# A change to a kernel

A Trainium2 kernel in Tile for eight cores. Each change is traced through the code before it is run; then its result is given, and at the end why.

## The inputs

From the reference program:

~~~python
kernel_name = 'mk_conv_attn_hybrid_d2_conv_nhwc256_r2_eed214'
~~~

The reference program's inputs, by name, type and shape, before any split over the cores:

~~~text
x: bfloat16 [4, 48, 48, 128]
L0_conv_sin: bfloat16 [48, 48, 16]
L0_conv_cos: bfloat16 [48, 48, 16]
L0_conv_mask: bfloat16 [8, 2304, 2304]
L0_conv_Wq: bfloat16 [128, 128]
L0_conv_bq: bfloat16 [128]
L0_conv_Wk: bfloat16 [128, 128]
L0_conv_bk: bfloat16 [128]
L0_conv_Wv: bfloat16 [128, 128]
L0_conv_bv: bfloat16 [128]
L0_conv_dw_w: bfloat16 [5, 5, 1, 128]
L0_conv_dw_b: bfloat16 [128]
L0_conv_Wo: bfloat16 [128, 128]
L0_conv_bo: bfloat16 [128]
L1_attn_Wq: bfloat16 [128, 128]
L1_attn_bq: bfloat16 [128]
L1_attn_Wk: bfloat16 [128, 128]
L1_attn_bk: bfloat16 [128]
L1_attn_Wv: bfloat16 [128, 128]
L1_attn_bv: bfloat16 [128]
L1_ffn_Wr: bfloat16 [128, 8]
L1_ffn_br: bfloat16 [8]
L1_ffn_W1: bfloat16 [8, 128, 256]
L1_ffn_b1: bfloat16 [8, 256]
L1_ffn_W2: bfloat16 [8, 256, 128]
L1_ffn_b2: bfloat16 [8, 128]
L1_ffn_gamma: bfloat16 [128]
L1_ffn_beta: bfloat16 [128]
~~~

## The kernel

This version passes the check below. Parts that the changes do not touch are left out, as marked.

~~~python
import concourse.bass as bass
import concourse.tile as tile
from concourse import mybir
from concourse.masks import make_identity
DT = mybir.dt
BF = DT.bfloat16
F32 = DT.float32
AF = mybir.ActivationFunctionType
ALU = mybir.AluOpType
AX = mybir.AxisListType
GROUPS = [list(range(8))]
NT = 2304
HS = 31
RT = 62
NTL = 38
NPAD = RT * NTL
NKP = 4
NQ = 8
PIECES = [(0, 2048), (2048, 2304)]
RT0 = 2048 // RT
def input_shard_spec():
    ax = ("core_a", "core_b", "hbm")
    return {
        "x": (("core_b", "hbm"), None, None, None),
        "L0_conv_cos": ("core_a", None, None),
        "L0_conv_sin": ("core_a", None, None),
        "L0_conv_mask": (ax, None, None),
        "L0_conv_bv": (ax,),
        "L0_conv_dw_w": (None, None, None, ax),
        "L0_conv_dw_b": (ax,),
    }
def kernel(tc, ins, outs):
# ... lines 33 to 41 left out
    dram = tc.tile_pool(name="dram", bufs=1, space=bass.MemoryType.DRAM)
    dp = dram.__enter__()
    def cct(shape, dtype, name):
        return cp.tile(shape, dtype, name=name)
# ... lines 46 to 83 left out
    G = cct([128, 128], BF, "G")
    bqf = cct([128, 1], F32, "bqf")
    gcol = cct([128, 1], F32, "gcol")
    vgb = cct([128, 3, 128], F32, "vgb")
    W1 = cct([128, 8, 256], BF, "W1")
    W2 = cct([128, 8, 2, 128], BF, "W2")
# ... lines 90 to 96 left out
    sendP = dp.tile([8, 16, NT], BF, name="sendP")
    sendO = [dp.tile([8, 16, n1 - n0], BF, name=f"sendO{j}") for j, (n0, n1) in enumerate(PIECES)]
    sendL = [dp.tile([8, n1 - n0], BF, name=f"sendL{j}") for j, (n0, n1) in enumerate(PIECES)]
    tmpL = dp.tile([8, PIECES[0][1]], BF, name="tmpL")
    loopc = tc.sbuf_pool(name="loopc", bufs=1)
    lc = loopc.__enter__()
    KP = [lc.tile([128, 2, NT], BF, name=f"kp{j}") for j in range(NKP)]
    Q = [lc.tile([128, 2, 2, 32], BF, name=f"q{j}") for j in range(NQ)]
    VA = lc.tile([128, 18, 4, 32], BF, name="va")
    C = lc.tile([128, NT], BF, name="c")
    QXN = (15, NTL - 15)
    QX1 = [lc.tile([128, 2, RT * n], BF, name=f"qx{j}") for j, n in enumerate(QXN)]
    dm = lc.tile([128, 2, 32], BF, name="dm")
    mask = ins["L0_conv_mask"]
    def load_kp(t):
        for h in range(2):
            m0 = t * RT + HS * h
            r = min(HS, NT - m0)
            if r > 0:
                nc.sync.dma_start(out=KP[t % NKP][64 * h + 33:64 * h + 33 + r], in_=mask[0, m0:m0 + r, :].unsqueeze(1).to_broadcast([r, 2, NT]))
    def build_q(t):
        qj = 0 if t < QXN[0] else 1
        o = (t - QXN[0] * qj) * RT
        nc.gpsimd.tensor_mul(Q[t % NQ][:], QX1[qj][:, :, o:o + 32].unsqueeze(2).to_broadcast([128, 2, 2, 32]),
                             dm[:].unsqueeze(1).to_broadcast([128, 2, 2, 32]))
    pro = tc.sbuf_pool(name="pro", bufs=1)
    pp = pro.__enter__()
    recvK, recvQ = [dp.tile([128, 1152], BF, name=n) for n in ("recvK", "recvQ")]
    recvT = pp.tile([128, 24, 48], BF, name="recvT")
    recvV = pp.tile([128, 8, 144], BF, name="recvV")
    MS = mybir.EngineType
    with tc.sbuf_pool(name="pro2", bufs=2) as pp2, tc.psum_pool(name="props", bufs=1) as ps:
        xt = pp2.tile([128, 18, 128], BF, name="xt", bufs=1)
        sc2 = pp2.tile([128, 2, 9, 16], BF, name="sc2", bufs=1)
        wall = pp2.tile([128, 3, 128], BF, name="wall", bufs=1)
        brow = pp.tile([1, 2, 128], BF, name="brow")
        bown = pp.tile([1, 2, 16], BF, name="bown")
        dww = pp.tile([25, 16], BF, name="dww")
# ... lines 135 to 143 left out
        fl = pp.tile([128, 2, 256], BF, name="fl")
        WL = pp2.tile([128, 2, 128], BF, name="WL", bufs=1)
        br4 = pp.tile([1, 2, 128], BF, name="br4")
        BO = pp.tile([1, 2, 8, 16], BF, name="BO")
        gm = pp.tile([128, 128], F32, name="gm")
        VP = pp.tile([128, 53, 52], BF, name="VP")
        dw8 = pp.tile([25, 8, 16], BF, name="dw8")
        me = pp.tile([128, 2], F32, name="me")
        xT = pp2.tile([128, NT], BF, name="xT", bufs=1)
        xTv = xT[:].rearrange("c (p i) -> c p i", i=18)
        xn = pp2.tile([128, 1152], BF, name="xn", bufs=1)
        CS = [pp2.tile([128, 128, 9], BF, name=f"CS{k}", bufs=1) for k in range(2)]
        C = [pp.tile([128, 1152], BF, name=f"C{k}") for k in range(2)]
        VT = pp.tile([128, 1152], BF, name="VT")
        Vt = pp.tile([128, 8, 9, 16], BF, name="Vt")
        st = pp2.tile([128, 6, 6], F32, name="st", bufs=1)
        warm1 = pp.tile([1, 1], BF, name="warm1")
        warm0 = pp.tile([1, 1], F32, name="warm0")
        def rot(dst, src):
            d2 = dst.rearrange("p s (i two) -> p s i two", two=2)
            s2 = src.rearrange("p s (i two) -> p s i two", two=2)
            nc.gpsimd.tensor_scalar(d2[:, :, :, 0], s2[:, :, :, 1], -1.0, None, ALU.mult)
            nc.gpsimd.tensor_copy(d2[:, :, :, 1], s2[:, :, :, 0])
        with tc.manual_schedule(engines={MS.PE, MS.DVE, MS.Pool, MS.Activation, MS.SP}):
# ... lines 168 to 189 left out
            sc8 = [pp2.tile([128, 9, 8, 16], BF, name=f"sc8{k}", bufs=1) for k in range(2)]
            for k in range(2):
                nc.scalar.copy(sc8[k][:], sc2[:, k].unsqueeze(2).to_broadcast([128, 9, 8, 16]))
            bcol = pp.tile([128, 7], F32, name="bcol")
            def bias_columns():
                bps = ps.tile([128, 4], F32, name="bps", tag="pj1", bufs=2)
                for k in range(4):
                    src = brow if k % 2 == 0 else br4
                    nc.tensor.matmul(bps[:, k:k + 1], lhsT=src[:, k // 2, :], rhs=ones[0:1, 0:1], start=True, stop=True)
                nc.scalar.copy(bcol[:, 0:4], bps[:])
            for g in range(3):
                tp = ps.tile([128, 6, 128], BF, name="tp", tag="tp", bufs=3)
# ... lines 202 to 207 left out
            nc.vector.bn_aggr(me[:], st[:].rearrange("p a b -> p (a b)"))
            nc.vector.scalar_tensor_tensor(me[:, 1:2], me[:, 0:1], me[:, 0:1], me[:, 1:2], ALU.mult, ALU.add)
            gps = ps.tile([128, 2], F32, name="gps", tag="small")
            nc.tensor.matmul(gps[:], lhsT=gm[:], rhs=me[:], start=True, stop=True)
            dsum = pp.tile([128, 2], F32, name="dsum")
# ... lines 213 to 217 left out
            ga = pp.tile([128, 2], F32, name="ga")
            def table(k):
                for g, n in ((0, 6), (6, 3)):
                    tp = ps.tile([128, 6, 128], BF, name="tp", tag="tp", bufs=3)
                    for i in range(n):
                        nc.tensor.transpose(tp[:, i, :], sc8[k][:, g + i].rearrange("p a d -> p (a d)"), ident[:])
                    nc.scalar.copy(CS[k][:, :, g:g + n], tp[:, 0:n].rearrange("c i p -> c p i"))
            nc.vector.tensor_copy(ga[:], gps[:])
            vr = pp.tile([128, 1], F32, name="vr")
            nc.vector.scalar_tensor_tensor(vr[:], ga[:, 0:1], ga[:, 0:1], ga[:, 1:2], ALU.mult, ALU.subtract)
            rs = pp.tile([128, 1], F32, name="rs")
            nc.scalar.activation(rs[:], vr[:], AF.Sqrt, bias=eps5[:], scale=-1.0)
            table(0)
            nc.vector.reciprocal(rs[:], rs[:])
            for c in range(3):
                nc.vector.tensor_scalar(xn[:, c * 384:(c + 1) * 384], xT[:, bass.ds(half * 1152 + c * 384, 384)], ga[:, 0:1], rs[:], ALU.subtract, ALU.mult)
            table(1)
            nc.gpsimd.memset(dm[:], 0.0)
# ... lines 236 to 238 left out
            def proj(s, engs):
                for c in range(3):
                    ab = []
                    cs_ = slice(c * 384, (c + 1) * 384)
                    for r in range(2):
                        pj = ps.tile([128, 384], F32, name=f"pj{r}", tag=f"pj{r}", bufs=2)
                        nc.tensor.matmul(pj[:], lhsT=wall[:, s, :] if r == 0 else WL[:, s, :], rhs=xn[:, cs_], start=True, stop=True)
                        t = pp2.tile([128, 384], F32, name=f"ab{r}", bufs=3)
                        bc_, cs = bcol[:, 2 * s + r:2 * s + r + 1], CS[r][:].rearrange("c p i -> c (p i)")[:, cs_]
                        if s == 0 and r == 0 and c > 0:
                            nc.scalar.activation(t[:], pj[:], AF.Identity, bias=bc_)
                            nc.gpsimd.tensor_mul(t[:], t[:], cs)
                        else:
                            nc.vector.scalar_tensor_tensor(t[:], pj[:], bc_, cs, ALU.add, ALU.mult)
                        ab.append(t)
                    engs[c].tensor_add(C[s][:, cs_], ab[0][:], ab[1][:])
            kv = recvK[:].rearrange("(f q r) n -> q r f n", f=2, q=2)
            qv = recvQ[:].rearrange("(f q r) n -> q r f n", f=2, q=2)
            def spread(j):
                for h in range(2):
                    for p in range(2):
                        nc.sync.dma_start(out=KP[j][64 * h:64 * h + 32, p, :].rearrange("r (f n) -> r f n", f=2), in_=kv[p])
            a2a = "R (S c) n -> S (R c) n"
            a = RT * QXN[0]
            with tc.collective(replica_groups=GROUPS, shared_outs=[recvK[:], recvQ[:], recvV[:], recvT[:]], sems=4) as cc:
# ... lines 264 to 276 left out
                for c in range(3):
                    pj = ps.tile([128, 384], F32, name="pvt", tag="pj0", bufs=2)
                    nc.tensor.matmul(pj[:], lhsT=wall[:, 2, :], rhs=xn[:, c * 384:(c + 1) * 384], start=True, stop=True)
                    nc.scalar.copy(VT[:, c * 384:(c + 1) * 384], pj[:])
                    pv = ps.tile([128, 3, 128], F32, name="pvv", tag="pj1", bufs=2)
# ... lines 282 to 300 left out
            bps2 = ps.tile([128, 2], F32, name="bps2", tag="small")
# ... lines 302 to 316 left out
        wps = ps.tile([128, 32], BF, name="wps", tag="small")
        nc.tensor.transpose(wps[:, 0:25], dw8[:].rearrange("p a d -> p (a d)"), ident[0:25, 0:25])
        dwT = pp.tile([128, 3, 5], F32, name="dwT")
# ... lines 320 to 325 left out
        DG = pp.tile([128, 3, 5, 64], BF, name="DG")
        id2 = pp.tile([128, 64], BF, name="id2")
# ... lines 328 to 332 left out
        LPs = pp.tile([128, 1152], BF, name="LPs")
        gate = pp.tile([1, 1], BF, name="gate")
    def weight_items():
        out = []
        def ld(o, i_):
            out.append(lambda: nc.gpsimd.dma_start(out=o, in_=i_))
        for k, nm in enumerate(("L1_attn_Wq", "L1_attn_Wk", "L1_attn_Wv")):
            ld(wqk[:, k, :], ins[nm][:, :])
# ... lines 341 to 358 left out
    def lepe_items(pool):
        out = []
        for q in range(12):
            box = []
            def conv_a(q=q, box=box):
                box.append(pool.tile([128, 2, 48], F32, name="lc", tag="aux"))
                conv_part(q, box[0], range(0, 8))
            def conv_b(q=q, box=box):
                conv_part(q, box[0], range(8, 15))
                nc.scalar.activation(LPs[:, q * 96:(q + 1) * 96], box[0][:].rearrange("p a b -> p (a b)"), AF.Identity, bias=bcol[:, 6:7])
            out += [conv_a, conv_b]
        def conv_part(q, pj, ks):
            for k in ks:
                j, kx = divmod(k, 5)
                for c in range(2):
                    y0 = 24 * c + 2 * q + 2 * j
                    nc.tensor.matmul(pj[64 * c:64 * c + 64], lhsT=DG[:, j, kx, :], rhs=VP[:, y0:y0 + 2, kx:kx + 48], start=k == 0, stop=k == 14)
        def send():
            for c in range(2):
                for b in range(4):
                    nc.gpsimd.dma_start(out=sendP[b:8:4, :, c * 1152:(c + 1) * 1152].rearrange("s d n -> d s n"),
                                      in_=LPs[64 * c + 16 * b:64 * c + 16 * b + 16, :].unsqueeze(1).to_broadcast([16, 2, 1152]))
        def send2(t):
            nc.gpsimd.tensor_copy(gate[:], Q[(t - 1) % NQ][32:33, 0, 0, 0:1])
            with tc.collective(replica_groups=GROUPS, shared_outs=[LPo[:]], sems=1) as cc:
                (recv,) = cc.sems
                n = cc.remote_dma_broadcast_einops(LPo[:], sendP[:], remote_sem=recv, rearrange="R S c n -> S (R c) n")
                cc.wait_inc(recv, n, acquire=[LPo[:]])
        out += [send, send2]
        def p_wt():
            tp = pool.tile([128, 2, 128], BF, name="tpw", tag="aux")
            for k in range(2):
                nc.tensor.transpose(tp[:, k, :], wqk[:, k, :], ident[:])
            nc.vector.tensor_copy(wT[:], tp[:])
            nc.vector.tensor_copy(wT0[:], wT[:, 1, 0:1])
            nc.vector.tensor_copy(wq0[:], wT[:, 0, 0:1])
            nc.vector.tensor_scalar(wqd[:], wT[:, 0, :], wq0[:], None, ALU.subtract)
            nc.vector.tensor_scalar(wTd[:], wT[:, 1, :], wT0[:], None, ALU.subtract)
        def p_g():
            gp = pool.tile([128, 264], F32, name="gp", tag="aux")
            nc.tensor.matmul(gp[:, 0:128], lhsT=wqd[:], rhs=wTd[:], start=True, stop=True)
            nc.tensor.matmul(gp[:, 132:260], lhsT=Mx[:], rhs=wqk[:, 2, :], start=True, stop=True)
            nc.tensor.matmul(gp[:, 128:129], lhsT=brw[:, 0, :], rhs=ones[0:1, 0:1], start=True, stop=True)
            nc.vector.tensor_copy(G[:], gp[:, 0:128])
            nc.vector.tensor_copy(wvp[:], gp[:, 132:260])
            nc.vector.tensor_copy(bqf[:], gp[:, 128:129])
        def p_b():
            bp = pool.tile([128, 4, 128], F32, name="bp", tag="aux")
            nc.tensor.matmul(bp[:, 3, 0:1], lhsT=wTd[:], rhs=bqf[:], start=True, stop=True)
            for k in range(3):
                nc.tensor.matmul(bp[:, k, :], lhsT=ones[0:1, :], rhs=brw[:, k + 1, :], start=True, stop=True)
            nc.vector.tensor_copy(vgb[:], bp[:, 0:3])
            nc.vector.tensor_copy(gcol[:], bp[:, 3, 0:1])
        def p_b1():
            bp = pool.tile([128, 16], BF, name="b1p", tag="aux")
            nc.tensor.transpose(bp[:], b1r[:], ident[0:16, 0:16])
            nc.vector.tensor_copy(b1[:].rearrange("p a b -> p (a b)"), bp[:])
        return out, [p_wt, p_g, p_b, p_b1]
    def exchange(j):
        n0, n1 = PIECES[j]
        n = n1 - n0
        eng = (nc.gpsimd, nc.gpsimd) if j == 0 else (nc.sync, nc.gpsimd)
        lsrc = Osb[16:128:32, n0:n1] if j == 0 else Rsb[16:128:32, n0 - RT0 * RT:n1 - RT0 * RT]
        ldst = (tmpL if j == 0 else sendL[j])[:]
        for s in range(2):
            eng[s].dma_start(out=ldst[4 * s:4 * s + 4, :], in_=lsrc)
# ... lines 425 to 438 left out
    def own(a, g):
        return a[:, bass.ds(half * 384 + g * 768, 384)].rearrange("c (p i) -> c i p", i=3)
    with tc.sbuf_pool(name="pt", bufs=2) as ptp, tc.sbuf_pool(name="mxp", bufs=4) as mp, \
            tc.psum_pool(name="s1", bufs=2) as s1p, tc.psum_pool(name="stp", bufs=3) as stp, \
            tc.psum_pool(name="auxp", bufs=1) as auxp:
        MX, MR, P_, PV_ = {}, {}, {}, {}
        def nset(t):
            return 2 if t * RT + HS < NT else 1
        def s1_item(t, c):
            w = 512 if c < 4 else 256
            ns = nset(t)
            if c == 0:
                MX[t] = mp.tile([128, 2, 5], F32, name="mx")
            a = s1p.tile([128, 2, 512], F32, name="s1")
# ... lines 453 to 457 left out
            if c == 4:
                MR[t] = mp.tile([128, 2], BF, name="m2")
                nc.vector.reduce_max(MR[t][:, 0:ns], MX[t][:, 0:ns], axis=AX.X)
        def tr_item(t):
            ns = nset(t)
            tr = auxp.tile([2, 4, 128], F32, name="tr", tag="aux")
            nc.tensor.matmul(tr[0:ns], lhsT=MR[t][:, 0:ns], rhs=id4[:], start=True, stop=True)
            mr = mp.tile([2, 128], BF, name="mr")
            nc.scalar.copy(mr[0:ns], tr[0:ns, 0])
            for h in range(ns):
                nc.sync.dma_start(out=Q[t % NQ][64 * h + 32:64 * h + 33].rearrange("o p b n -> o (p b n)"), in_=mr[h:h + 1, :])
        def st_item(t, k):
            ns = nset(t)
            if k == 0:
                P_[t] = ptp.tile([128, 2, 18, 4, 32], BF, name="P")
            nm = 4 if k < 4 else 2
            aa = [stp.tile([128, 4, 4, 32], F32, name="st") for _ in range(ns)]
            for j in range(nm):
# ... lines 476 to 484 left out
        def pv_item(t, part):
            ns = nset(t)
            if part == 0:
                PV_[t] = auxp.tile([128, 2, 32], F32, name="pv", tag="aux")
# ... lines 489 to 500 left out
        PIECE_AT = {-(-n1 // RT) - 1: j for j, (n0, n1) in enumerate(PIECES)}
        LAG = 2
        AHEAD = 5
# ... lines 504 to 507 left out
        with tc.manual_schedule(engines={mybir.EngineType.PE, mybir.EngineType.Pool}):
            for t in range(NTL + LAG + 1):
# ... lines 510 to 513 left out
                if t == 20:
                    nc.gpsimd.tensor_copy(Mx[:], ident[:])
                    nc.gpsimd.tensor_scalar(Mx[0:1, :], ident[0:1, :], 1.0, None, ALU.subtract)
                    nc.gpsimd.tensor_copy(wr[:], wrb[:])
                    nc.gpsimd.tensor_copy(br[:], brb[:])
                    for g in range(3):
                        nc.gpsimd.tensor_copy(LPoO[:, 3 * g:3 * g + 3], own(LPo, g))
                for c in range(5):
# ... lines 522 to 525 left out
                    if c in (3, 4) and t >= 3 and lep:
                        f = lep.pop(0)
                        f(t) if f is not None and f.__name__ == 'send2' else f()
                    if (t, c) in ((NTL, 3), (NTL + 1, 2), (NTL + 1, 4), (NTL + 2, 2)):
                        prep.pop(0)()
                    if c == 1 and 1 <= t <= NTL:
                        tr_item(t - 1)
                    if c == 0:
                        pvc = (0, 0) if lep or t >= NTL else (2, 3)
                    for part in range(2):
                        if c == pvc[part] and t >= LAG + 1:
                            pv_item(t - LAG - 1, part)
    pro.__exit__(None, None, None)
    loopc.__exit__(None, None, None)
    late = tc.sbuf_pool(name="late", bufs=1)
    lp_ = late.__enter__()
    def ct(shape, dtype, name):
        return lp_.tile(shape, dtype, name=name)
    tnT = ct([128, NT], BF, "tnT")
    VB = ct([128, 18, 130], BF, "VB")
    QP = ct([128, 1152], BF, "QP")
    T2o = ct([128, 9, 128], F32, "T2o")
    nc.gpsimd.memset(VB[:, :, 128:129], 1.0)
    def ln_rows(pool, src, i0, n, mvv, rr, nm, name, root=False):
        for i in range(i0, i0 + n):
            stt = pool.tile([128, 6], F32, name=name + "st", tag=name + "st", bufs=4)
            nc.vector.bn_stats(stt[:], src(i))
            nc.vector.bn_aggr(mvv[:, i, :], stt[:])
        sl = slice(i0, i0 + n)
        if root:
            nc.scalar.activation(rr[:, sl], mvv[:, sl, 1], AF.Sqrt, bias=eps5[:])
            nc.vector.reciprocal(rr[:, sl], rr[:, sl])
        else:
            nc.vector.tensor_scalar_add(rr[:, sl], mvv[:, sl, 1], 1e-5)
            nc.gpsimd.tensor_tensor(rr[:, sl], rr[:, sl], mhalf[:, sl], ALU.pow)
        if nm is None:
            return
        nc.vector.scalar_tensor_tensor(nm[:, sl], mvv[:, sl, 0], -1.0, rr[:, sl], ALU.mult, ALU.mult)
    def t2o_item(g, psum, tag):
        tp = psum.tile([128, 3, 128], F32, name="to", tag=tag)
        tpf = tp[:].rearrange("p a b -> p (a b)")
        nc.tensor.matmul(tpf, lhsT=ident[:], rhs=xoO[:, g * 3:g * 3 + 3, :].rearrange("p a b -> p (a b)"), start=True, stop=False, skip_group_check=True)
        nc.tensor.matmul(tpf, lhsT=ones[0:1, :], rhs=bor[:].rearrange("o a b -> o (a b)"), start=False, stop=False, skip_group_check=True)
        nc.tensor.matmul(tpf, lhsT=ones[0:1, :], rhs=bvr[:].rearrange("o a b -> o (a b)"), start=False, stop=False, skip_group_check=True)
        for i in range(3):
            k = g * 3 + i
            nc.tensor.matmul(tp[:, i, :], lhsT=ATo[:, k, :], rhs=wo[:], start=False, stop=False, skip_group_check=True)
            nc.tensor.matmul(tp[:, i, :], lhsT=LPoO[:, k, :], rhs=wo[:], start=False, stop=i == 2, skip_group_check=True)
        nc.scalar.copy(T2o[:, g * 3:g * 3 + 3, :], tp[:])
    def max_row(pool, psum, tag, m, g):
        m2 = pool.tile([128, 3], BF, name="m2")
        nc.vector.reduce_max(m2[:], m[:], axis=AX.X)
        mr = psum.tile([1, 3, 128], F32, name="mr", tag=tag)
        for j in range(3):
            nc.tensor.matmul(mr[:, j, :], lhsT=m2[:, j:j + 1], rhs=ident[:], start=True, stop=True)
        nc.scalar.copy(QP[0:1, g * 384:(g + 1) * 384], mr[:].rearrange("o a b -> o (a b)"))
    AT = ct([128, NT], BF, "AT")
    ATo = ct([128, 9, 128], BF, "ATo")
    with tc.sbuf_pool(name="p2", bufs=1) as pp, tc.psum_pool(name="p2t", bufs=4) as tps, \
            tc.psum_pool(name="p2m", bufs=2) as mmp, tc.psum_pool(name="p2a", bufs=2) as s1p:
        tn = pp.tile([128, 18, 128], BF, name="tn")
        nc.gpsimd.memset(tn[:, :, 0:1], -1.0)
        mvv = pp.tile([128, 18, 2], F32, name="mvv")
        rr = pp.tile([128, 18], F32, name="rr")
        nm = pp.tile([128, 18], F32, name="nm")
        tt = {}
        def prefill(g):
            tt[g] = tps.tile([128, 3, 128], F32, name="tt")
            nc.tensor.matmul(tt[g][:].rearrange("p a b -> p (a b)"), lhsT=ident[:], rhs=xo[:, g * 3:g * 3 + 3, :].rearrange("p a b -> p (a b)"), start=True, stop=False, skip_group_check=True)
            nc.tensor.matmul(tt[g][:].rearrange("p a b -> p (a b)"), lhsT=ones[0:1, :], rhs=bor[:].rearrange("o a b -> o (a b)"), start=False, stop=False, skip_group_check=True)
            for i in range(3):
                k = g * 3 + i
                nc.tensor.matmul(tt[g][:, i, :], lhsT=LPo[:, k * 128:(k + 1) * 128], rhs=wo[:], start=False, stop=False, skip_group_check=True)
        segs = [(k, 3) for k in range(0, 18, 3)]
        def tile_of(k):
            return tt[k // 3][:, k % 3, :]
        DTN = (3, 9, 15)
        def parts(k0, nk):
            out = []
            for j, (n0, n1) in enumerate(PIECES):
                lo, hi = max(n0, k0 * 128), min(n1, (k0 + nk) * 128)
                if lo < hi:
                    out.append((j, n0, lo, hi))
            return out
        BC, VP2, TP2 = {}, {}, {}
        def bc_mm(k0, nk):
            BC[k0] = mmp.tile([128, 384], F32, name="bc", tag="mm")
            for j, n0, lo, hi in parts(k0, nk):
                nc.tensor.matmul(BC[k0][:, lo - k0 * 128:hi - k0 * 128], lhsT=E8[:].rearrange("p a b -> p (a b)"), rhs=LTp[j][:, lo - n0:hi - n0], start=True, stop=True)
        def at_mm(k0, nk):
            for j, n0, lo, hi in parts(k0, nk):
                nc.vector.tensor_tensor(AT[:, lo:hi], OTp[j][:, lo - n0:hi - n0], BC[k0][:, lo - k0 * 128:hi - k0 * 128], ALU.mult)
            for k in range(k0, k0 + nk):
                nc.tensor.matmul(tile_of(k), lhsT=AT[:, k * 128:(k + 1) * 128], rhs=wo[:], start=False, stop=True, skip_group_check=True)
        def stats(k0, nk):
            sts = [pp.tile([128, 6], F32, name="l1st", tag="l1st", bufs=6) for _ in range(nk)]
            for i in range(nk):
                nc.vector.bn_stats(sts[i][:], tile_of(k0 + i))
            for i in range(nk):
                nc.vector.bn_aggr(mvv[:, k0 + i, :], sts[i][:])
        def root(k0, nk):
            nc.scalar.activation(rr[:, k0:k0 + nk], mvv[:, k0:k0 + nk, 1], AF.Sqrt, bias=eps5[:])
        def norm1(k0, nk):
            sl = slice(k0, k0 + nk)
            nc.vector.reciprocal(rr[:, sl], rr[:, sl])
            nc.vector.scalar_tensor_tensor(nm[:, sl], mvv[:, sl, 0], -1.0, rr[:, sl], ALU.mult, ALU.mult)
            for k in range(k0, k0 + nk):
                if k0 in DTN:
                    nc.vector.tensor_scalar(tn[:, k, 1:128], tile_of(k)[:, 1:128], rr[:, k:k + 1], nm[:, k:k + 1], ALU.mult, ALU.add)
                else:
                    nc.scalar.activation(tn[:, k, 1:128], tile_of(k)[:, 1:128], AF.Identity, bias=nm[:, k:k + 1], scale=rr[:, k:k + 1])
        def tn_tr(k0, nk):
            tp = mmp.tile([128, 3, 128], BF, name="tp2", tag="mm")
            for i in range(nk):
                nc.tensor.transpose(tp[:, i, :], tn[:, k0 + i, :], ident[:])
            nc.scalar.copy(tnT[:, k0 * 128:(k0 + nk) * 128], tp[:, 0:nk].rearrange("p a b -> p (a b)"))
        def v_mm(k0, nk):
            vp = VP2[k0] = mmp.tile([128, 3, 128], F32, name="vp", tag="mm")
            for i in range(nk):
                k = k0 + i
                nc.tensor.matmul(vp[:, i, :], lhsT=tnT[:, k * 128:(k + 1) * 128], rhs=wvp[:], start=True, stop=True)
        def v_out(k0, nk):
            nc.scalar.copy(VB[:, k0:k0 + nk, 0:128], VP2[k0][:, 0:nk])
        m0 = pp.tile([128, 3, 5], F32, name="m0")
        def q_item(g):
            qp_ = mmp.tile([128, 384], F32, name="qp", tag="mm")
            nc.tensor.matmul(qp_[:].rearrange("c (a b) -> c a b", a=3), lhsT=G[:], rhs=own(tnT, g), start=True, stop=True)
            nc.scalar.activation(QP[:, g * 384:(g + 1) * 384], qp_[:], AF.Identity, bias=gcol[:])
        def max0(j, c):
            if c < 4:
                a = s1p.tile([128, 512], F32, name="a", tag="a")
                nc.tensor.matmul(a[:], lhsT=QP[:, j * 128:(j + 1) * 128], rhs=tnT[:, c * 512:(c + 1) * 512], start=True, stop=True)
                nc.vector.reduce_max(m0[:, j, c:c + 1], a[:], axis=AX.X)
            else:
                js = ([0, 1], [2])[j]
                a = s1p.tile([128, 2, 256], F32, name="a", tag="a")
                for e, q in enumerate(js):
                    nc.tensor.matmul(a[:, e, :], lhsT=QP[:, q * 128:(q + 1) * 128], rhs=tnT[:, 2048:2304], start=True, stop=True)
                nc.vector.reduce_max(m0[:, js[0]:js[-1] + 1, 4], a[:, 0:len(js), :], axis=AX.X)
        MAXAT = {(5, stats): 1, (5, tn_tr): 1, (6, norm1): 1, (6, stats): 2, (6, tn_tr): 1, (7, norm1): 1, (7, tn_tr): 2}
        todo = [(j, c) for c in range(5) for j in range(3) if (j, c) != (2, 4)]
        with tc.manual_schedule(engines={mybir.EngineType.PE, mybir.EngineType.DVE, mybir.EngineType.Activation}):
# ... lines 668 to 670 left out
            for step in range(len(segs) + 3):
                for d, f in ((3, v_mm), (-1, bc_mm), (0, at_mm), (3, v_out), (2, norm1), (1, stats), (1, root), (2, tn_tr)):
                    if 0 <= step - d < len(segs):
                        f(*segs[step - d])
                    if (step, f) in MAXAT:
                        for _ in range(MAXAT[step, f]):
                            max0(*todo.pop(0))
                if step in (2, 3):
                    prefill(step + 2)
                if step in (3, 5):
                    q_item((step - 3) // 2)
                if step in (4, 6, 7):
                    g = (4, 6, 7).index(step)
                    nc.gpsimd.tensor_copy(ATo[:, 3 * g:3 * g + 3], own(AT, g))
            q_item(2)
            warm = pp.tile([128, 1], BF, name="warm")
            nc.scalar.activation(warm[:], QP[:, 1151:1152], AF.Exp, scale=0.0)
            for i, (j, c) in enumerate(todo):
                max0(j, c)
                if i in (1, 3):
                    t2o_item(i // 2, mmp, "mm")
            max_row(pp, mmp, "mm", m0, 0)
    u = ct([128, 9, 128], F32, "u")
    ub = ct([128, 9, 128], BF, "ub")
    uT = ct([128, 1152], BF, "uT")
    ssum = ct([128, 1], F32, "ssum")
    sall = ct([128, 8, 1], F32, "sall")
    with tc.sbuf_pool(name="p3", bufs=2) as pp, tc.psum_pool(name="p3s1", bufs=3) as s1p, \
            tc.psum_pool(name="p3st", bufs=3) as stp, tc.psum_pool(name="p3pv", bufs=1) as pvp, tc.psum_pool(name="p3m", bufs=1) as mmp:
        mv2 = pp.tile([128, 9, 2], F32, name="mv2", bufs=1)
        rr2 = pp.tile([128, 9], F32, name="rr2", bufs=1)
        nm2 = pp.tile([128, 9], F32, name="nm2", bufs=1)
        M_, P3, PV3 = {}, {}, {}
        def max_items(g):
            out = []
            M_[g] = pp.tile([128, 3, 5], F32, name="m")
            m = M_[g]
            def big(j, c):
                a = s1p.tile([128, 512], F32, name="a", tag="a")
                nc.tensor.matmul(a[:], lhsT=QP[:, (g * 3 + j) * 128:(g * 3 + j + 1) * 128], rhs=tnT[:, c * 512:(c + 1) * 512], start=True, stop=True)
                nc.vector.reduce_max(m[:, j, c:c + 1], a[:], axis=AX.X)
            def rest(js):
                a = s1p.tile([128, 2, 256], F32, name="a", tag="a")
                for e, j in enumerate(js):
                    nc.tensor.matmul(a[:, e, :], lhsT=QP[:, (g * 3 + j) * 128:(g * 3 + j + 1) * 128], rhs=tnT[:, 2048:2304], start=True, stop=True)
                nc.vector.reduce_max(m[:, js[0]:js[-1] + 1, 4], a[:, 0:len(js), :], axis=AX.X)
            for j in range(3):
                for c in range(4):
                    out.append(lambda j=j, c=c: big(j, c))
            out.append(lambda: rest([0, 1]))
            out.append(lambda: rest([2]))
            return out
        def st3(g, i):
            if i == 0:
                P3[g] = pp.tile([128, 18, 384], BF, name="P")
            st = stp.tile([128, 384], F32, name="st")
            nc.tensor.matmul(st[:], lhsT=tnT[:, i * 128:(i + 1) * 128], rhs=QP[:, g * 384:(g + 1) * 384], start=True, stop=True)
            nc.scalar.activation(P3[g][:, i, :], st[:], AF.Exp)
        def pv3(g, i):
            if i == 0:
                PV3[g] = pvp.tile([128, 3, 130], F32, name="pv")
            pv = PV3[g]
            for j in range(3):
                nc.tensor.matmul(pv[:, j, 0:129], lhsT=P3[g][:, i, j * 128:(j + 1) * 128], rhs=VB[:, i, 0:129],
                                 start=(i == 0 and j == 0), stop=i == 17, skip_group_check=True)
        def fin3(g):
            pv = PV3[g]
            rl = pp.tile([128, 3, 1], F32, name="rl")
            nc.vector.reciprocal(rl[:], pv[:, :, 128:129])
            for j in range(3):
                k = g * 3 + j
                nc.vector.scalar_tensor_tensor(T2o[:, k, :], pv[:, j, 0:128], rl[:, j, :], T2o[:, k, :], ALU.mult, ALU.add)
            ln_rows(pp, lambda i: T2o[:, i, :], g * 3, 3, mv2, rr2, nm2, "l2")
            for k in range(g * 3, g * 3 + 3):
                if g < 2:
                    nc.gpsimd.tensor_scalar(ub[:, k, :], T2o[:, k, :], rr2[:, k:k + 1], nm2[:, k:k + 1], ALU.mult, ALU.add)
                else:
                    nc.scalar.activation(ub[:, k, :], T2o[:, k, :], AF.Identity, bias=nm2[:, k:k + 1], scale=rr2[:, k:k + 1])
                nc.vector.tensor_scalar(u[:, k, :], T2o[:, k, :], rr2[:, k:k + 1], nm2[:, k:k + 1], ALU.mult, ALU.add)
        def tr3(g):
            tp = mmp.tile([128, 3, 128], BF, name="tp3", tag="m")
            for i in range(3):
                nc.tensor.transpose(tp[:, i, :], ub[:, g * 3 + i, :], ident[:])
            nc.vector.tensor_copy(uT[:, g * 384:(g + 1) * 384], tp[:].rearrange("p a b -> p (a b)"))
        with tc.manual_schedule(engines={mybir.EngineType.PE}):
            nxt = []
            LAG3 = 3
            for s in range(54 + LAG3):
                g, i = divmod(s, 18)
                if s < 54:
                    if i == 0 and g < 2:
                        nxt = max_items(g + 1)
                    st3(g, i)
                    if nxt:
                        nxt.pop(0)()
                    if s == 8:
                        t2o_item(2, mmp, "m")
                    if i == 16 and g < 2:
                        max_row(pp, mmp, "m", M_[g + 1], g + 1)
                    if i == 13 and g > 0:
                        tr3(g - 1)
                if s >= LAG3:
                    pv3((s - LAG3) // 18, (s - LAG3) % 18)
                    if (s - LAG3) % 18 == 17:
                        fin3((s - LAG3) // 18)
            sp = mmp.tile([128, 1], F32, name="sp", tag="m")
            for i in range(9):
                nc.tensor.matmul(sp[:], lhsT=ub[:, i, :], rhs=ones[:, 0:1], start=i == 0, stop=i == 8)
            nc.vector.tensor_copy(ssum[:], sp[:])
            tr3(2)
        with tc.collective(replica_groups=GROUPS, shared_outs=[sall[:]], sems=1) as cc:
            (recv,) = cc.sems
            n = cc.remote_dma_broadcast_einops(sall[:], ssum[:], remote_sem=recv, repeat="R p c -> S p R c")
            cc.wait_inc(recv, n, acquire=[sall[:]])
    with tc.sbuf_pool(name="p4", bufs=1) as pp, tc.psum_pool(name="p4ps", bufs=2) as ps:
        nc.gpsimd.tensor_add(T2o[:], T2o[:], vgb[:, 2:3, :].to_broadcast([128, 9, 128]))
        m5 = pp.tile([128, 5], F32, name="m5")
        s2 = sall[:].rearrange("p (h b) o -> p b (h o)", h=2)
        nc.vector.tensor_add(m5[:, 0:4], s2[:, :, 0], s2[:, :, 1])
        nc.vector.tensor_scalar_mul(m5[:, 0:4], m5[:, 0:4], 1.0 / NT)
        nc.vector.tensor_copy(m5[:, 4:5], m5[:, bass.ds(bo, 1)])
        lp = ps.tile([5, 8], F32, name="lp", tag="mm")
        nc.tensor.matmul(lp[:], lhsT=m5[:], rhs=wr[:], start=True, stop=False)
        nc.tensor.matmul(lp[:], lhsT=onesf[0:1, 0:5], rhs=br[:], start=False, stop=True)
        def softmax(src, np_, w, name, scale=None):
            mxx = pp.tile([np_, 1], F32, name=name + "m")
            nc.vector.tensor_reduce(mxx[:], src, op=ALU.max, axis=AX.X, negate=True)
            e = pp.tile([np_, w], F32, name=name + "e")
            s = pp.tile([np_, 1], F32, name=name + "s")
            nc.scalar.activation(e[:], src, AF.Exp, bias=mxx[:], accum_out=s[:])
            nc.vector.reciprocal(s[:], s[:])
            nc.vector.tensor_scalar_mul(e[:], e[:], s[:])
            return e
        sel = pp.tile([5, 2], F32, name="sel")
        nc.gpsimd.tensor_copy(sel[:, 0:1], identf[0:5, 4:5])
        nc.gpsimd.tensor_scalar(sel[:, 1:2], identf[0:5, 4:5], -float(NT), float(NT), ALU.mult, ALU.add)
        rw = softmax(lp[:], 5, 8, "sa")
        rp = ps.tile([1, 2, 8], F32, name="rp", tag="mm")
        for k in range(2):
            nc.tensor.matmul(rp[:, k, :], lhsT=sel[:, k:k + 1], rhs=rw[:], start=True, stop=True)
        sc = pp.tile([1, 8], F32, name="sc")
        nc.vector.reciprocal(sc[:], rp[:, 1, :])
        nc.vector.tensor_scalar(sc[:], sc[:], 1440.0, 1.0, ALU.mult, ALU.min)
        nc.vector.tensor_mul(sc[:], sc[:], rp[:, 0, :])
        rw2 = softmax(sc[:], 1, 8, "sb")
        mv8 = pp.tile([1, 8], F32, name="mv8")
        mi8 = pp.tile([1, 8], DT.uint32, name="mi8")
        nc.vector.max_with_indices(mv8[:], mi8[:], rw2[:])
        nmx = pp.tile([1, 1], F32, name="nmx")
        nc.vector.tensor_scalar_mul(nmx[:], mv8[:, 0:1], -1.0)
        tw = pp.tile([1, 2], F32, name="tw")
        tws = pp.tile([1, 1], F32, name="tws")
        nc.scalar.activation(tw[:], mv8[:, 0:2], AF.Exp, bias=nmx[:], accum_out=tws[:])
        warm = pp.tile([1, 1], F32, name="warm")
        nc.scalar.activation(warm[:], tws[:], AF.Gelu)
        W1s = pp.tile([128, 2, 256], BF, name="W1s")
        W2s = pp.tile([128, 2, 2, 128], BF, name="W2s")
        b1s = pp.tile([128, 2, 2], F32, name="b1s")
        b2t = pp.tile([1, 2, 128], F32, name="b2t")
        b2s = pp.tile([1, 128], BF, name="b2s")
        twb = pp.tile([128, 2], F32, name="twb")
        es = []
        for k in range(2):
            e = nc.vector.value_load(mi8[0:1, k:k + 1], min_val=0, max_val=7)
            es.append(e)
            nc.vector.tensor_copy(W1s[:, k:k + 1, :], W1[:, bass.ds(e, 1), :])
            nc.vector.tensor_copy(b1s[:, k:k + 1, :], b1[:, bass.ds(e, 1), :])
        nc.vector.reciprocal(tws[:], tws[:])
        nc.vector.tensor_scalar_mul(tw[:], tw[:], tws[:])
        wp = ps.tile([128, 2], F32, name="wp", tag="mm")
        nc.tensor.matmul(wp[:], lhsT=onesf[0:1, :], rhs=tw[:], start=True, stop=True)
        nc.vector.tensor_copy(twb[:], wp[:])
        for k, e in enumerate(es):
            nc.vector.tensor_scalar_mul(W2s[:, k:k + 1], W2[:, bass.ds(e, 1)], twb[:, k:k + 1])
            nc.vector.tensor_scalar_mul(b2t[:, k:k + 1, :], b2r[:, bass.ds(e, 1), :], twb[0:1, k:k + 1])
        nc.vector.tensor_add(b2s[:], b2t[:, 0, :], b2t[:, 1, :])
        HT = pp.tile([128, 4, 1152], BF, name="HT")
        R = pp.tile([128, 9, 128], F32, name="R")
        mv3 = pp.tile([128, 9, 2], F32, name="mv3")
        rr3 = pp.tile([128, 9], F32, name="rr3")
        Z = pp.tile([128, 9, 128], F32, name="Z")
        CH = [(0, 3), (3, 3), (6, 3)]
        mine = [pp.tile([128, n, 128], BF, name=f"mine{g}") for g, (k0, n) in enumerate(CH)]
        every = [pp.tile([128, 8, n * 128], BF, name=f"every{g}") for g, (k0, n) in enumerate(CH)]
        def hidden(g):
            for f in range(4):
                hp = ps.tile([128, 384], F32, name="hp", tag="hp", bufs=4)
                nc.tensor.matmul(hp[:], lhsT=W1s[:, f // 2, (f % 2) * 128:(f % 2 + 1) * 128], rhs=uT[:, g * 384:(g + 1) * 384], start=True, stop=True)
                nc.scalar.activation(HT[:, f, g * 384:(g + 1) * 384], hp[:], AF.Gelu, bias=b1s[:, f // 2, f % 2:f % 2 + 1])
        YP = {}
        def second(g):
            YP[g] = ps.tile([128, 3, 128], F32, name="yp", tag="yp", bufs=2)
            for i in range(3):
                k = g * 3 + i
                for f in range(4):
                    nc.tensor.matmul(YP[g][:, i, :], lhsT=HT[:, f, k * 128:(k + 1) * 128], rhs=W2s[:, f // 2, f % 2, :], start=f == 0, stop=False)
                nc.tensor.matmul(YP[g][:, i, :], lhsT=ones[0:1, :], rhs=b2s[:], start=False, stop=True)
        def norm(g):
            k0, n = CH[g]
            gs = slice(k0, k0 + n)
            nc.vector.tensor_add(R[:, gs, :], YP[g][:], u[:, gs, :])
            ln_rows(pp, lambda i: R[:, i, :], k0, n, mv3, rr3, None, "l3", root=True)
            for k in range(k0, k0 + n):
                nc.vector.scalar_tensor_tensor(Z[:, k, :], R[:, k, :], mv3[:, k, 0:1], vgb[:, 1, :], ALU.subtract, ALU.mult)
                nc.vector.scalar_tensor_tensor(mine[g][:, k - k0, :], Z[:, k, :], rr3[:, k:k + 1], T2o[:, k, :], ALU.mult, ALU.add)
        ov = outf.rearrange("(b g h p i) c -> g h p b (i c)", b=4, g=3, h=2, p=128)
        with tc.collective(replica_groups=GROUPS, shared_outs=[e[:] for e in every], sems=3) as cc:
            ns = []
            def bcast(g):
                ns.append(cc.remote_dma_broadcast_einops(every[g][:], mine[g][:].rearrange("p a b -> p (a b)"), remote_sem=cc.sems[g], repeat="R p f -> S p R f"))
            with tc.manual_schedule(engines={mybir.EngineType.PE, mybir.EngineType.Activation}):
                hidden(0)
                hidden(1)
                second(0)
                hidden(2)
                second(1)
                second(2)
                for g in range(3):
                    norm(g)
                    bcast(g)
            for g in range(3):
                cc.wait_inc(cc.sems[g], ns[g], acquire=[every[g][:]])
        for g, (k0, n) in enumerate(CH):
            for h, eng in ((0, nc.sync), (1, nc.scalar)):
                eng.dma_start(out=ov[g, h], in_=every[g][:, 4 * h:4 * h + 4, :])
    late.__exit__(None, None, None)
    dram.__exit__(None, None, None)
    const.__exit__(None, None, None)
~~~

## The check

Each version is built for the chip and then run in the instruction-level simulator with its race detector on. The run must end, and the outputs must be finite and agree with the reference within bounds. A version can fail by a data race, a semaphore race, a deadlock, NaN or inf, wrong values, a read of memory that it has not written, or a refusal by the build. The simulator fills memory that was never written with NaN and refuses most reads of bytes that still belong to an earlier tile. Tile gives a tile its slot at its first write; tiles of one tag take their slots in the order in which the code first writes them, while other ready work may be reordered; a deadlock over slots is found when the kernel is built.

## Change 1, to the kernel above

~~~diff
--- before.py
+++ after.py
@@ -869,9 +869,10 @@
             k0, n = CH[g]
             gs = slice(k0, k0 + n)
             nc.vector.tensor_add(R[:, gs, :], YP[g][:], u[:, gs, :])
-            ln_rows(pp, lambda i: R[:, i, :], k0, n, mv3, rr3, None, "l3", root=True)
+            ln_rows(pp, lambda i: R[:, i, :], k0, n, mv3, rr3, None, "l3", root=g > 0)
+            zeng = nc.gpsimd if g < 2 else nc.vector
             for k in range(k0, k0 + n):
-                nc.vector.scalar_tensor_tensor(Z[:, k, :], R[:, k, :], mv3[:, k, 0:1], vgb[:, 1, :], ALU.subtract, ALU.mult)
+                zeng.scalar_tensor_tensor(Z[:, k, :], R[:, k, :], mv3[:, k, 0:1], vgb[:, 1, :], ALU.subtract, ALU.mult)
                 nc.vector.scalar_tensor_tensor(mine[g][:, k - k0, :], Z[:, k, :], rr3[:, k:k + 1], T2o[:, k, :], ALU.mult, ALU.add)
         ov = outf.rearrange("(b g h p i) c -> g h p b (i c)", b=4, g=3, h=2, p=128)
         with tc.collective(replica_groups=GROUPS, shared_outs=[e[:] for e in every], sems=3) as cc:
~~~

### Trace

1. The diff, in order.
 - `root=True` becomes `root=g > 0`. This touches `rr3[:, 0:3]`, `mhalf[:, 0:3]` and `eps5`.
 - `zeng` is new: `nc.gpsimd` for g 0 and 1, `nc.vector` for g 2.
 - The `Z[:, k, :]` instruction moves to `zeng`. It reads `R`, `mv3` and `vgb[:, 1, :]` and writes `Z`.
 - No tile, tag, semaphore or PSUM bank is added.

2. Value of `rr3` for g=0. The non-root branch runs `tensor_scalar_add(rr[:, sl], mvv[:, sl, 1], 1e-5)` and then a Pool `tensor_tensor(..., mhalf[:, sl], ALU.pow)`. Is this the same number as the root branch? That branch takes Sqrt(var + eps5) and then the reciprocal. If `mhalf` holds -0.5, pow gives (var + 1e-5)^-0.5, the same quantity. The definitions of `mhalf` and `eps5` are in lines left out. However, `fin3` already sends groups 0, 1 and 2 through the pow branch with `root=False`, so columns 0 to 8 of `mhalf` are written and read as a normalising exponent by the time p3 runs. The slice for g=0 is 0:3, inside that range.

3. Does `mhalf` outlive p3? `ln_rows` sits after `loopc` and `pro` have closed and takes `mhalf` from the enclosing scope. No printed line between p3 and p4 allocates or closes it; only `const`, `dram` and `late` remain open there, and they close at the end. The read therefore finds the bytes that p3 read.

4. Trips of `norm`.
 - g=0: k is 0, 1, 2, `Z` on Pool, pow on Pool.
 - g=1: k is 3, 4, 5, `Z` on Pool, Sqrt on ScalarE and reciprocal on VectorE.
 - g=2: k is 6, 7, 8, `Z` on VectorE as before.
 Each writes its own 128 fp32 columns of `Z`, and no slot rotates. `nm` is None, so the early return still applies.

5. PSUM on Pool? `R` comes from `pp.tile([128, 9, 128], F32, name="R")`, and `Z` and `mv3` are p4 SBUF tiles. `vgb` is a `cct` SBUF tile, filled by `nc.vector.tensor_copy(vgb[:], bp[:, 0:3])`. The only PSUM read, `YP[g]`, stays in the VectorE `tensor_add`. The Trainium skill's GPSIMD page forbids PSUM to that engine, and this operand set has none.

6. Is the instruction legal on Pool? Every printed `scalar_tensor_tensor` of the passing code is on VectorE; Pool runs `tensor_scalar`, `tensor_tensor`, `tensor_mul` and copies. The new form is (R - mean) * gain: one `[128, 1]` fp32 scalar and two fp32 SBUF inputs starting at partition 0. Pool already takes per-partition scalars in `nc.gpsimd.tensor_scalar(ub[:, k, :], ..., rr2[:, k:k + 1], nm2[:, k:k + 1], ...)`, and two tensor inputs in `tensor_tensor`. The Trainium skill does not say whether the combined form is accepted there. This remains open as a build risk.

7. Ordering across engines. VectorE writes `R` and `mv3`, Pool reads them and writes `Z`, and VectorE reads `Z` into `mine`. All are tracked tiles outside any critical section, so Tile emits the RAW waits, and likewise for `rr3` written by the Pool pow. Stale reads between Q7 cores need a different partition; each core here reads its own rows. `T2o` was last written by `nc.gpsimd.tensor_add`, and its reader is unchanged.

8. Can Pool block behind the collective? `bcast(g)` follows `norm(g)` for g=0, 1, 2, and the `wait_inc` calls come after all three. Pool's `Z` work for g=1 depends on `R` and `mv3` from local matmuls only, never on a received `every`. Pool is outside `manual_schedule(engines={PE, Activation})`, so Tile may place it among ready work. No dependency edge runs from a receive back to `norm`, hence no cycle.

9. ScalarE stream: for g=0 one Sqrt disappears, and the Sqrt calls for g=1 and g=2 stay after `hidden(2)`. The removed `reciprocal` took only the wait on that Sqrt with it; `mine[0]` now waits on pow instead.

10. Weighing. Values, lifetimes and ordering close on printed lines. The riskiest new access is Pool's `scalar_tensor_tensor` on `R`; its all-SBUF fp32 operands close the memory question, while engine support stays partly open. A pass is expected, with a build refusal as the main alternative.

Verdict before the run: it passes the check (chance of passing: 66 in 100).

### Result

The version was refused by the build.

~~~text
ValueError: I-10030: Engine Pool is invalid for TensorScalarPtr instruction. Must be DVE. A scalar_tensor_tensor runs only on the Vector engine (DVE), and the compiler refuses the program. Use nc.vector.scalar_tensor_tensor
~~~

## Trying a fix

Step 6 left exactly this open. The message's Pool engine is `zeng` for g 0 and 1, and its TensorScalarPtr is the moved `zeng.scalar_tensor_tensor` on `Z`. The subtract and multiply must become two Pool instructions of accepted kinds; g=2 stays on VectorE.

~~~diff
--- before.py
+++ after.py
@@ -871,7 +871,10 @@
             nc.vector.tensor_add(R[:, gs, :], YP[g][:], u[:, gs, :])
             ln_rows(pp, lambda i: R[:, i, :], k0, n, mv3, rr3, None, "l3", root=g > 0)
-            zeng = nc.gpsimd if g < 2 else nc.vector
             for k in range(k0, k0 + n):
-                zeng.scalar_tensor_tensor(Z[:, k, :], R[:, k, :], mv3[:, k, 0:1], vgb[:, 1, :], ALU.subtract, ALU.mult)
+                if g < 2:
+                    nc.gpsimd.tensor_scalar(Z[:, k, :], R[:, k, :], mv3[:, k, 0:1], None, ALU.subtract)
+                    nc.gpsimd.tensor_mul(Z[:, k, :], Z[:, k, :], vgb[:, 1, :])
+                else:
+                    nc.vector.scalar_tensor_tensor(Z[:, k, :], R[:, k, :], mv3[:, k, 0:1], vgb[:, 1, :], ALU.subtract, ALU.mult)
                 nc.vector.scalar_tensor_tensor(mine[g][:, k - k0, :], Z[:, k, :], rr3[:, k:k + 1], T2o[:, k, :], ALU.mult, ALU.add)
         ov = outf.rearrange("(b g h p i) c -> g h p b (i c)", b=4, g=3, h=2, p=128)
~~~

Pool already runs `tensor_scalar` with per-partition scalars and an in-place `tensor_mul`, so both replacements have printed precedents. The fp32 difference stored in `Z` is then multiplied by the same gain. Six Pool instructions replace three in each of two groups, with no new tile or bank; tracked dependencies order them. The remaining risk is a second fault that the build refusal hid, such as the Pool pow on `rr3` or its placement beside the broadcasts. Chance of passing: 88 in 100.

The patched version passed the check.

The run confirms that `tensor_scalar` followed by an in-place `tensor_mul` is accepted on Pool, and that the outputs stay within bounds with `root=g > 0` kept; the patched version was not run on a chip. The patch cures the fault for the check. It keeps the `Z` work of g 0 and 1 on Pool and gives up only the fused form, at one more instruction for each k. No other printed line issues that form on Pool.

## Why change 1 failed

The rule that decides the case comes from the builder's message: a `scalar_tensor_tensor` is accepted on VectorE alone, whatever its operands, memory or values. Before the change the `Z` line named `nc.vector` directly, and that engine name alone protected it.

On a chip. The build refuses this version, so no program exists and nothing reaches a chip.

The trace in hindsight. Step 6 named the right risk and weighed it wrongly. It noted that every printed `scalar_tensor_tensor` is on VectorE, and then took Pool's `tensor_scalar` and `tensor_tensor` as weight for the combined form. Support for two separate instructions says nothing of a third. The printed code pointed the other way, even in `ln_rows`: there the `nm` line has only SBUF operands and is `nc.vector`, although the `pow` of the non-root branch just before it is a `nc.gpsimd.tensor_tensor`. Step 10 then ranked a pass above the refusal it had named.

Step 9 is incomplete: it names the wait of `mine[0]` on pow, but neither the VectorE `tensor_scalar_add` that precedes the pow nor the wait of Pool on that add. This does not bear on the result. Steps 2 and 3 on the pow branch agree with the patched version, which keeps that branch for g=0 and passed.

Step 4 is wrong that no slot rotates. `ln_rows` takes nine tiles of tag `l3st` from `bufs=4`, and the three `YP` tiles of tag `yp` share `bufs=2`. The change alters neither, and the patched version passed with both.

Step 8 is wrong that no dependency edge runs from a receive back to `norm`. The received `sall` goes through `m5` and the softmaxes into the choice of `W1s` and `W2s`, and so through `YP[g]` into `R`. That receive belongs to the earlier collective, so the edge makes no cycle with the sends of `mine`. The `cc.wait_inc` calls on `every` themselves hold no engine.

To carry over. When a change moves `scalar_tensor_tensor` from `nc.vector` to `nc.gpsimd`, check that exact instruction against the engine: Pool accepting `tensor_scalar` and `tensor_tensor` does not make the fused form legal, and the builder requires VectorE for it. Where the work has to stay on Pool, and Pool accepts both operations and all operands (none in PSUM), split it into those two instructions.
